# A change to a kernel

A Trainium2 kernel in Tile for eight cores. Each change is traced through the code before it is run; then its result is given, and at the end why.

## The inputs

From the reference program:

~~~python
kernel_name = 'mk_seq_postln_d1_jaxref_r8_88af9b'
_drawn_inputs = setup_float32
def setup_float32(seed: int=0):
    np.random.seed(seed)
    _w = jnp.asarray
    def _L0_attn_setup():
        import jax, jax.numpy as jnp
        import numpy as np
        N_HEADS = 16
        MODEL_DIM = 128
        INPUT_DIM = 128
        HEAD_DIM = MODEL_DIM // N_HEADS
        key = jax.random.key(0)
        k_x, k_wq, k_bq, k_wo, k_bo = jax.random.split(key, 5)
        B, S = (2, 256)
        x = jax.random.normal(k_x, (B, S, INPUT_DIM), dtype=jnp.float32)
        lim1 = 1.0 / np.sqrt(INPUT_DIM)
        w_qkv = jax.random.uniform(k_wq, (INPUT_DIM, 3 * MODEL_DIM), minval=-lim1, maxval=lim1, dtype=jnp.float32)
        b_qkv = jax.random.uniform(k_bq, (3 * MODEL_DIM,), minval=-lim1, maxval=lim1, dtype=jnp.float32)
        lim2 = 1.0 / np.sqrt(MODEL_DIM)
        w_out = jax.random.uniform(k_wo, (MODEL_DIM, MODEL_DIM), minval=-lim2, maxval=lim2, dtype=jnp.float32)
        b_out = jax.random.uniform(k_bo, (MODEL_DIM,), minval=-lim2, maxval=lim2, dtype=jnp.float32)
        return {'x': x, 'w_qkv': w_qkv, 'b_qkv': b_qkv, 'w_out': w_out, 'b_out': b_out}
    _L0_attn_in = _L0_attn_setup()
    def _L0_ffn_setup():
        import jax, jax.numpy as jnp
        import numpy as np
        D_MODEL, FF_DIM = (128, 256)
        N_SHARED, N_ROUTED, TOP_K = (1, 8, 2)
        BATCH, SEQ = (2, 256)
        key = jax.random.key(0)
        ks = jax.random.split(key, 8)
        init = lambda k, shape: jax.random.normal(k, shape, jnp.float32) * 0.02
        x = jax.random.normal(ks[0], (BATCH, SEQ, D_MODEL), jnp.float32)
        Wg = init(ks[1], (D_MODEL, N_ROUTED))
        Ws1 = init(ks[2], (D_MODEL, FF_DIM))
        Ws3 = init(ks[3], (D_MODEL, FF_DIM))
        Ws2 = init(ks[4], (FF_DIM, D_MODEL))
        We1 = init(ks[5], (N_ROUTED, D_MODEL, FF_DIM))
        We3 = init(ks[6], (N_ROUTED, D_MODEL, FF_DIM))
        We2 = init(ks[7], (N_ROUTED, FF_DIM, D_MODEL))
        return {'x': x, 'Wg': Wg, 'Ws1': Ws1, 'Ws3': Ws3, 'Ws2': Ws2, 'We1': We1, 'We3': We3, 'We2': We2}
    _L0_ffn_in = _L0_ffn_setup()
    _d = {'L0_attn_x': _L0_attn_in['x'], 'L0_attn_w_qkv': _L0_attn_in['w_qkv'], 'L0_attn_b_qkv': _L0_attn_in['b_qkv'], 'L0_attn_w_out': _L0_attn_in['w_out'], 'L0_attn_b_out': _L0_attn_in['b_out'], 'L0_ffn_Wg': _L0_ffn_in['Wg'], 'L0_ffn_Ws1': _L0_ffn_in['Ws1'], 'L0_ffn_Ws3': _L0_ffn_in['Ws3'], 'L0_ffn_Ws2': _L0_ffn_in['Ws2'], 'L0_ffn_We1': _L0_ffn_in['We1'], 'L0_ffn_We3': _L0_ffn_in['We3'], 'L0_ffn_We2': _L0_ffn_in['We2']}
    _x0 = _d['L0_attn_x']
    _d['L0_attn_x'] = jax.random.normal(jax.random.fold_in(jax.random.key(0), 1), (8, 512, 128), dtype=_x0.dtype)
    del _x0
    return _d
def setup_float32(seed=0):
    import zlib
    import numpy as np
    out = dict(_drawn_inputs(seed))
    spreads = {}
    factors = {'L0_attn_w_qkv': 3.569,
     'L0_attn_b_qkv': 6.055,
     'L0_attn_w_out': 3.353,
     'L0_ffn_Wg': 8.0,
     'L0_ffn_Ws1': 8.0,
     'L0_ffn_Ws3': 8.0,
     'L0_ffn_Ws2': 8.0,
     'L0_ffn_We1': 8.0,
     'L0_ffn_We3': 8.0,
     'L0_ffn_We2': 8.0}
    for name, (base, spread) in spreads.items():
        noise = np.random.default_rng([zlib.crc32(name.encode()), seed]).standard_normal(out[name].shape)
        drawn = base * np.exp(spread * noise) if base else spread * noise
        out[name] = jnp.asarray(drawn.astype(out[name].dtype))
    for name, factor in factors.items():
        out[name] = (out[name] * factor).astype(out[name].dtype)
    return out
def setup_inputs():
    return {k: jnp.asarray(v).astype(jnp.bfloat16) for k, v in setup_float32(0).items()}
~~~

## The kernel

This version passes the check below.

~~~python
import numpy as np
import ml_dtypes
import concourse.bass as bass
import concourse.tile as tile
from concourse import mybir
from concourse.replica_groups import get_cc_xor_peer_info
F32 = mybir.dt.float32
F16 = mybir.dt.float16
BF = mybir.dt.bfloat16
I32 = mybir.dt.int32
ALU = mybir.AluOpType
ACTF = mybir.ActivationFunctionType
AX = mybir.AxisListType
NP_BF = ml_dtypes.bfloat16
RS8 = float(1.0 / np.sqrt(8.0))
def input_shard_spec():
    return {"L0_attn_x": (("core_a", "core_b", "hbm"), None, None)}
def _consts():
    cf = np.zeros((128, 130), np.float32)
    cf[:, :128] = np.eye(128)
    for j in range(4):
        cf[32 * j + 16:32 * j + 24, 128] = 1.0
        cf[32 * j + 8:32 * j + 16, 129] = 1.0
    a10 = np.zeros((10, 128), np.float32)
    for j in range(4):
        for d in range(8):
            for a in range(3):
                a10[d, 32 * j + 8 * a + d] = 1.0
        a10[8, 32 * j + 24] = 1.0
        a10[9, 32 * j + 25] = 1.0
    sel = np.zeros((4, 128), np.float32)
    for g in range(4):
        sel[g, 32 * g:32 * g + 32] = 1.0
    r2 = np.zeros((2, 32), np.float32)
    r2[1, :16] = 1.0
    r2[0, 16:] = 1.0
    return cf, a10.astype(NP_BF), sel.astype(NP_BF), r2.astype(NP_BF)
def kernel(tc, ins, outs):
    nc = tc.nc
    x, out = ins["L0_attn_x"], outs[0]
    cf_np, a10_np, sel_np, r2_np = _consts()
    cf_d = nc.inline_tensor(cf_np)
    idb_d = nc.inline_tensor(np.eye(128).astype(NP_BF))
    a10_d = nc.inline_tensor(a10_np)
    sel_d = nc.inline_tensor(sel_np)
    r2_d = nc.inline_tensor(r2_np)
    import contextlib
    with contextlib.ExitStack() as st:
        cp = st.enter_context(tc.tile_pool(name="cp", bufs=1))
        wk = st.enter_context(tc.tile_pool(name="wk", bufs=3))
        ps = st.enter_context(tc.tile_pool(name="ps", bufs=1, space=bass.MemoryType.PSUM))
        def ct(shape, dt, name):
            return cp.tile(shape, dt, name=name)
        xs = ct([128, 4, 128], BF, "xs")
        nc.sync.dma_start(out=xs[:], in_=x[:, :, :].rearrange("b (t q) c -> t (b q) c", q=4))
        wqkv = ct([128, 384], BF, "wqkv")
        nc.scalar.dma_start(out=wqkv[:], in_=ins["L0_attn_w_qkv"][:, :])
        idb = ct([128, 128], BF, "idb")
        nc.sync.dma_start(out=idb[:], in_=idb_d[:, :])
        cf = ct([128, 130], F32, "cf")
        nc.scalar.dma_start(out=cf[:], in_=cf_d[:, :])
        idf = cf[:, 0:128]
        a10 = ct([10, 128], BF, "a10")
        nc.sync.dma_start(out=a10[:], in_=a10_d[:, :])
        sel = ct([4, 128], BF, "sel")
        nc.sync.dma_start(out=sel[:], in_=sel_d[:, :])
        bqk = ct([10, 32], BF, "bqk")
        bq_src = ins["L0_attn_b_qkv"][:].rearrange("(g a d) -> d a g", a=3, d=8)
        with nc.allow_non_contiguous_dma("tiny bias"):
            for a in range(2):
                nc.sync.dma_start(out=bqk[0:8, 16 * a:16 * a + 16], in_=bq_src[:, a, :])
            nc.sync.dma_start(out=bqk[8:10, :], in_=r2_d[:, :])
            bv = ct([4, 4, 8], BF, "bv")
            nc.sync.dma_start(
                out=bv[:],
                in_=ins["L0_attn_b_qkv"][:].rearrange("(c gi a d) -> gi c a d", c=4, a=3, d=8)[:, :, 2, :])
        wo = ct([128, 128], BF, "wo")
        nc.gpsimd.dma_start(out=wo[:], in_=ins["L0_attn_w_out"][:, :])
        bo = ct([128, 128], BF, "bo")
        nc.gpsimd.dma_start(out=bo[:], in_=ins["L0_attn_b_out"][:].partition_broadcast(128))
        wg = ct([128, 8], BF, "wg")
        nc.gpsimd.dma_start(out=wg[:], in_=ins["L0_ffn_Wg"][:, :])
        w1 = ct([128, 9, 256], BF, "w1")
        w3 = ct([128, 9, 256], BF, "w3")
        w2 = ct([128, 9, 2, 128], BF, "w2")
        nc.gpsimd.dma_start(out=w1[:, 0], in_=ins["L0_ffn_Ws1"][:, :])
        nc.gpsimd.dma_start(out=w3[:, 0], in_=ins["L0_ffn_Ws3"][:, :])
        nc.gpsimd.dma_start(out=w2[:, 0], in_=ins["L0_ffn_Ws2"][:, :].rearrange("(a f) d -> f a d", a=2))
        nc.gpsimd.dma_start(out=w1[:, 1:9], in_=ins["L0_ffn_We1"][:, :, :].rearrange("e d f -> d e f"))
        nc.gpsimd.dma_start(out=w3[:, 1:9], in_=ins["L0_ffn_We3"][:, :, :].rearrange("e d f -> d e f"))
        nc.gpsimd.dma_start(out=w2[:, 1:9].rearrange("f e a d -> f (e a) d"),
                            in_=ins["L0_ffn_We2"][:, :, :].rearrange("e (a f) d -> f (e a) d", a=2))
        G = ct([128, 8, 4, 128], BF, "G")
        nc.gpsimd.memset(G[:], 0.0)
        wo32 = ct([128, 128], F32, "wo32")
        nc.gpsimd.tensor_copy(wo32[:], wo[:])
        wg32 = ct([128, 8], F32, "wg32")
        nc.gpsimd.tensor_copy(wg32[:], wg[:])
        wrep = ct([128, 2, 16, 3, 8], BF, "wrep")
        wv4 = wqkv[:].rearrange("p (g a d) -> p g a d", a=3, d=8)
        for a in range(2):
            for r in range(3):
                nc.gpsimd.tensor_copy(wrep[:, a, :, r, :], wv4[:, :, a, :])
        xT = ct([128, 512], BF, "xT")
        xtp = ps.tile([128, 4, 128], BF, name="xtp", tag="qk")
        for q in range(4):
            nc.tensor.transpose(xtp[:, q, :], xs[:, q, :], idb[:])
        nc.vector.tensor_copy(xT[:].rearrange("c (t q) -> c q t", q=4), xtp[:])
        xb = ct([128, 4, 128], F32, "xb")
        nc.gpsimd.tensor_tensor(out=xb[:], in0=xs[:], in1=bo[:].unsqueeze(1).to_broadcast([128, 4, 128]), op=ALU.add)
        vaug = ct([128, 16, 4, 17], F16, "vaug")
        nc.gpsimd.memset(vaug[:, :, :, 8:9], 1.0)
        vp = ps.tile([128, 16, 4, 8], F32, name="vp", tag="sc", bufs=2)
        nc.tensor.matmul(vp[:], lhsT=sel[:], rhs=bv[:].unsqueeze(1).to_broadcast([4, 16, 4, 8]),
                         start=True, stop=False, skip_group_check=True)
        for h in range(16):
            for gi in range(4):
                nc.tensor.matmul(vp[32 * gi:32 * gi + 32, h], lhsT=xT[:, 32 * h:32 * h + 32],
                                 rhs=wqkv[:].rearrange("p (c g a d) -> p g c a d", c=4, a=3, d=8)[:, gi, :, 2, :],
                                 start=False, stop=(h == 15), skip_group_check=True)
        nc.vector.tensor_copy(vaug[:, :, :, 0:8], vp[:])
        nc.vector.tensor_tensor(out=vaug[:, :, :, 9:17], in0=vp[:], in1=vaug[:, :, :, 0:8], op=ALU.subtract)
        KT = ct([128, 4, 512], BF, "KT")
        QT = ct([128, 4, 512], BF, "QT")
        QT1 = ct([128, 4, 512], BF, "QT1")
        CP = [ct([128, 4, 128], BF, f"CP{i}") for i in range(2)]
        for t_ in CP:
            nc.gpsimd.memset(t_[:], 0.0)
        vals = ct([128, 4, 128], F32, "vals")
        def proj(J, a, pt):
            bsl = bqk[:, 16 * a:16 * a + 16]
            if a == 0:
                rhs = bsl.rearrange("p (gh qt) -> p qt gh", qt=4).unsqueeze(2).to_broadcast([10, 4, 32, 4])
                o = pt[:].rearrange("p (qt s gh) -> p qt s gh", qt=4, gh=4)
            else:
                rhs = bsl.unsqueeze(2).to_broadcast([10, 16, 32])
                o = pt[:].rearrange("p (g s) -> p g s", g=16)
            nc.tensor.matmul(o, lhsT=a10[:], rhs=rhs, start=True, stop=False, skip_group_check=True)
            for g in range(16):
                for j in range(4):
                    h = 4 * J + j
                    if a == 0:
                        oo = pt[32 * j:32 * j + 24].rearrange("p (qt s gh) -> p qt s gh", qt=4, gh=4)[:, g % 4, :, g // 4]
                    else:
                        oo = pt[32 * j:32 * j + 24, 32 * g:32 * g + 32]
                    nc.tensor.matmul(oo, lhsT=wrep[:, a, g].rearrange("p r d -> p (r d)"),
                                     rhs=xT[:, 32 * h:32 * h + 32],
                                     start=False, stop=True, skip_group_check=True)
        def build_qk(J):
            kp = ps.tile([128, 512], F32, name="kp", tag="qk")
            proj(J, 1, kp)
            hk = wk.tile([128, 512], BF, name="hk", tag="hk", bufs=2)
            nc.scalar.activation(hk[:], kp[:], ACTF.Copy, scale=cf[:, 129:130])
            nc.vector.tensor_tensor(out=KT[:, J], in0=kp[:], in1=hk[:], op=ALU.subtract)
            qp = ps.tile([128, 512], F32, name="qp", tag="qk")
            proj(J, 0, qp)
            hq = wk.tile([128, 512], BF, name="hq", tag="hk", bufs=2)
            nc.scalar.activation(hq[:], qp[:], ACTF.Copy, scale=cf[:, 128:129])
            nc.vector.tensor_tensor(out=QT1[:, J], in0=qp[:], in1=hq[:], op=ALU.subtract)
            cpt = CP[J % 2]
            for qt in range(4):
                for j in range(4):
                    mx = ps.tile([128, 512], F32, name="mx", tag="mx", bufs=2)
                    nc.tensor.matmul(mx[:], lhsT=QT1[32 * j:32 * j + 24, J, 128 * qt:128 * qt + 128],
                                     rhs=KT[32 * j:32 * j + 24, J], start=True, stop=True)
                    nc.vector.tensor_reduce(out=cpt[:, qt, 32 * j + 24:32 * j + 25], in_=mx[:],
                                            axis=AX.X, op=ALU.max, negate=True)
                nc.tensor.matmul(qp[:, 128 * qt:128 * qt + 128], lhsT=cpt[:, qt, :], rhs=idb[:],
                                 start=False, stop=True, skip_group_check=True)
            nc.vector.tensor_tensor(out=QT[:, J], in0=qp[:], in1=hq[:], op=ALU.subtract)
        def attend(J):
            acc = ps.tile([128, 4, 4, 17], F32, name="acc", tag="acc")
            first = True
            for jp in range(2):
                for c in range(4):
                    sc = ps.tile([128, 2, 512], F32, name="sc", tag="sc", bufs=2)
                    for i in range(2):
                        j = 2 * jp + i
                        nc.tensor.matmul(sc[:, i], lhsT=KT[32 * j:32 * j + 26, J, 128 * c:128 * c + 128],
                                         rhs=QT[32 * j:32 * j + 26, J], start=True, stop=True)
                    P = wk.tile([128, 2, 512], F16, name="P", tag="P", bufs=3)
                    nc.scalar.activation(P[:], sc[:], ACTF.Exp, scale=RS8)
                    for i in range(2):
                        j = 2 * jp + i
                        for qt in range(4):
                            nc.tensor.matmul(acc[:, qt, j, :], lhsT=P[:, i, 128 * qt:128 * qt + 128],
                                             rhs=vaug[:, 4 * J + j, c, :], start=first,
                                             stop=(c == 3), skip_group_check=True)
                            first = False
            a_sb = wk.tile([128, 4, 4, 17], F32, name="a_sb", tag="a_sb", bufs=2)
            nc.vector.tensor_copy(a_sb[:], acc[:])
            rec = wk.tile([128, 4, 4], F32, name="rec", tag="rec", bufs=2)
            nc.vector.reciprocal(rec[:], a_sb[:, :, :, 8])
            sm = wk.tile([128, 4, 4, 8], F32, name="sm", tag="sm", bufs=2)
            nc.vector.tensor_tensor(out=sm[:], in0=a_sb[:, :, :, 0:8], in1=a_sb[:, :, :, 9:17], op=ALU.add)
            nc.vector.tensor_tensor(out=vals[:, :, 32 * J:32 * J + 32].rearrange("p q (j d) -> p q j d", d=8),
                                    in0=sm[:], in1=rec[:].unsqueeze(3).to_broadcast([128, 4, 4, 8]), op=ALU.mult)
        for J in range(4):
            build_qk(J)
            attend(J)
        def layernorm(z, dst, tag):
            stt = wk.tile([128, 4, 6], F32, name="st" + tag, tag="st")
            mv = wk.tile([128, 4, 2], F32, name="mv" + tag, tag="mv")
            for q in range(4):
                nc.vector.bn_stats(out=stt[:, q, :], in_=z[:, q, :])
            for q in range(4):
                nc.vector.bn_aggr(out=mv[:, q, :], in_=stt[:, q, :])
            v = wk.tile([128, 4], F32, name="v" + tag, tag="lnv")
            nc.vector.tensor_scalar(out=v[:], in0=mv[:, :, 1], scalar1=1e-5, scalar2=None, op0=ALU.add)
            nv = wk.tile([128, 4], F32, name="nv" + tag, tag="lnnv")
            nc.vector.tensor_scalar(out=nv[:], in0=mv[:, :, 1], scalar1=1e-5, scalar2=-0.5, op0=ALU.add, op1=ALU.mult)
            yi = wk.tile([128, 4], I32, name="yi" + tag, tag="lnyi")
            nc.vector.tensor_scalar(out=yi[:], in0=v[:].bitcast(I32), scalar1=1, scalar2=None,
                                    op0=ALU.logical_shift_right)
            y = wk.tile([128, 4], F32, name="y" + tag, tag="lny")
            nc.vector.tensor_scalar(out=y[:].bitcast(I32), in0=yi[:], scalar1=-1, scalar2=0x5F3759DF,
                                    op0=ALU.mult, op1=ALU.add)
            t = wk.tile([128, 4], F32, name="t" + tag, tag="lnt")
            for _ in range(3):
                nc.vector.tensor_tensor(out=t[:], in0=y[:], in1=y[:], op=ALU.mult)
                nc.vector.tensor_tensor(out=t[:], in0=t[:], in1=nv[:], op=ALU.mult)
                nc.vector.scalar_tensor_tensor(out=y[:], in0=t[:], scalar=1.5, in1=y[:], op0=ALU.add, op1=ALU.mult)
            for q in range(4):
                nc.vector.tensor_scalar(out=dst[:, q, :], in0=z[:, q, :], scalar1=mv[:, q, 0:1],
                                        scalar2=y[:, q:q + 1], op0=ALU.subtract, op1=ALU.mult)
        vtp = ps.tile([128, 4, 128], F32, name="vtp", tag="mx", bufs=2)
        for q in range(4):
            nc.tensor.transpose(vtp[:, q, :], vals[:, q, :], idf)
        vT = ct([128, 4, 128], F32, "vT")
        nc.vector.tensor_copy(vT[:], vtp[:])
        aop = ps.tile([128, 4, 128], F32, name="aop", tag="mx", bufs=2)
        for q in range(4):
            nc.tensor.matmul(aop[:, q, :], lhsT=vT[:, q, :], rhs=wo32[:], start=True, stop=True)
        z1 = ct([128, 4, 128], F32, "z1")
        nc.vector.tensor_tensor(out=z1[:], in0=aop[:], in1=xb[:], op=ALU.add)
        x1 = ct([128, 4, 128], F32, "x1")
        layernorm(z1, x1, "a")
        x1p = ps.tile([128, 4, 128], F32, name="x1p", tag="mx", bufs=2)
        for q in range(4):
            nc.tensor.transpose(x1p[:, q, :], x1[:, q, :], idf)
        x1T = ct([128, 4, 128], F32, "x1T")
        x1Tb = ct([128, 4, 128], BF, "x1Tb")
        nc.vector.tensor_copy(x1Tb[:], x1p[:])
        nc.scalar.activation(x1T[:], x1p[:], ACTF.Copy)
        lg = ps.tile([128, 4, 8], F32, name="lg", tag="qk")
        for q in range(4):
            nc.tensor.matmul(lg[:, q, :], lhsT=x1T[:, q, :], rhs=wg32[:], start=True, stop=True)
        ge = ct([128, 4, 8], F32, "ge")
        nc.scalar.activation(ge[:], lg[:], ACTF.Exp, scale=-1.0)
        nc.vector.tensor_scalar(out=ge[:], in0=ge[:], scalar1=1.0, scalar2=None, op0=ALU.add)
        sg = ct([128, 4, 8], F32, "sg")
        nc.vector.reciprocal(sg[:], ge[:])
        top = ct([128, 4, 8], F32, "top")
        for q in range(4):
            nc.vector.max(out=top[:, q, :], in_=sg[:, q, :])
        den = ct([128, 4], F32, "den")
        nc.vector.tensor_tensor(out=den[:], in0=top[:, :, 0], in1=top[:, :, 1], op=ALU.add)
        rden = ct([128, 4], F32, "rden")
        nc.vector.reciprocal(rden[:], den[:])
        wsel = ct([128, 4, 8], F32, "wsel")
        wbf = ct([128, 4, 8], BF, "wbf")
        nc.vector.tensor_tensor(out=wsel[:], in0=sg[:], in1=top[:, :, 1:2].to_broadcast([128, 4, 8]), op=ALU.is_ge)
        nc.vector.tensor_tensor(out=wsel[:], in0=wsel[:], in1=sg[:], op=ALU.mult)
        nc.vector.tensor_tensor(out=wbf[:], in0=wsel[:], in1=rden[:].unsqueeze(2).to_broadcast([128, 4, 8]), op=ALU.mult)
        xw = [x1Tb]
        for e in range(8):
            wb = ps.tile([128, 4, 128], F32, name="wb", tag="mx", bufs=2)
            for q in range(4):
                nc.tensor.matmul(wb[:, q, :], lhsT=wbf[:, q, e:e + 1].to_broadcast([128, 128]), rhs=idb[:],
                                 start=True, stop=True)
            xe = ct([128, 4, 128], BF, f"xw{e}")
            nc.vector.tensor_tensor(out=xe[:], in0=wb[:], in1=x1Tb[:], op=ALU.mult)
            xw.append(xe)
        op = ps.tile([128, 4, 128], F32, name="op", tag="acc")
        first = True
        for e in range(9):
            for f in range(2):
                hp = ps.tile([128, 2, 512], F32, name="hp", tag="sc", bufs=2)
                nc.tensor.matmul(hp[:, 0], lhsT=w1[:, e, 128 * f:128 * f + 128],
                                 rhs=x1Tb[:].rearrange("p q t -> p (q t)"), start=True, stop=True)
                nc.tensor.matmul(hp[:, 1], lhsT=w3[:, e, 128 * f:128 * f + 128],
                                 rhs=xw[e][:].rearrange("p q t -> p (q t)"), start=True, stop=True)
                u = wk.tile([128, 512], BF, name="u", tag="u")
                nc.scalar.activation(u[:], hp[:, 0], ACTF.Silu)
                hh = wk.tile([128, 512], BF, name="hh", tag="hh")
                nc.vector.tensor_tensor(out=hh[:], in0=u[:], in1=hp[:, 1], op=ALU.mult)
                for q in range(4):
                    nc.tensor.matmul(op[:, q, :], lhsT=hh[:, 128 * q:128 * q + 128], rhs=w2[:, e, f, :],
                                     start=first, stop=(e == 8 and f == 1), skip_group_check=True)
                    first = False
        z2 = ct([128, 4, 128], F32, "z2")
        nc.vector.scalar_tensor_tensor(out=z2[:], in0=op[:], scalar=1.0 / 3.0, in1=x1[:], op0=ALU.mult, op1=ALU.add)
        layernorm(z2, G[:, 0], "b")
        with tc.collective(replica_groups=[list(range(8))], shared_outs=[G[:]], sems=1) as cc:
            (recv,) = cc.sems
            for arm in tc.SwitchCoreId([mybir.EngineType.Pool]):
                r = arm.logical % 8
                if r:
                    p = get_cc_xor_peer_info(arm.logical, r, node_id_4=arm.node_id_4)
                    cc.remote_dma(G[:, r], G[:, 0], remote_sem=recv, pid=p.peer_pid,
                                  routing_id=p.peer_routing_id, dma_engine_mask=p.peer_dma_mask)
                else:
                    tot = 0
                    for s in range(1, 8):
                        p = get_cc_xor_peer_info(arm.logical + s, s, node_id_4=arm.node_id_4)
                        tot += bin(p.peer_dma_mask).count("1")
                    cc.wait_entry_barrier(synchronizes=[G[:]])
                    cc.wait_inc(recv, tot, acquire=[G[:]])
        nc.sync.dma_start(out=out[:, :, :].rearrange("r (t q) d -> t r (q d)", q=4),
                          in_=G[:].rearrange("t r q d -> t r (q d)"))
~~~

## The check

Each version is built for the chip and then run in the instruction-level simulator with its race detector on. The run must end, and the outputs must be finite and agree with the reference within bounds. A version can fail by a data race, a semaphore race, a deadlock, NaN or inf, wrong values, a read of memory that it has not written, or a refusal by the build. The simulator fills memory that was never written with NaN and refuses most reads of bytes that still belong to an earlier tile. Tile gives a tile its slot at its first write; tiles of one tag take their slots in the order in which the code first writes them, while other ready work may be reordered; a deadlock over slots is found when the kernel is built. The race detector takes semaphore waits and drains, with what follows from them, as order. Queue order serves between TensorE's matmuls and transposes, except in the row-tile case below; on another engine it does not order a compute instruction's write after an earlier compute instruction's read, whatever the distance. It also counts as data races, when nothing orders them, two engines on one PSUM bank and 32-partition quadrant, reads included; two matmuls from different row tiles of one tiling mode into one bank and quadrant; and two Pool instructions in which different Q7 cores both read or both write the same 16 partitions, the cores being counted from each operand's start partition. A wait on an engine's compute instruction covers its earlier compute instructions. Most reads of SBUF or PSUM bytes last written under another tensor's name are refused, padding included.

## Change 1, to the kernel above

~~~diff
--- before.py
+++ after.py
@@ -75,58 +75,46 @@
                 out=bv[:],
                 in_=ins["L0_attn_b_qkv"][:].rearrange("(c gi a d) -> gi c a d", c=4, a=3, d=8)[:, :, 2, :])
         wo = ct([128, 128], BF, "wo")
-        nc.gpsimd.dma_start(out=wo[:], in_=ins["L0_attn_w_out"][:, :])
+        nc.sync.dma_start(out=wo[:], in_=ins["L0_attn_w_out"][:, :])
         bo = ct([128, 128], BF, "bo")
-        nc.gpsimd.dma_start(out=bo[:], in_=ins["L0_attn_b_out"][:].partition_broadcast(128))
+        nc.sync.dma_start(out=bo[:], in_=ins["L0_attn_b_out"][:].partition_broadcast(128))
         wg = ct([128, 8], BF, "wg")
-        nc.gpsimd.dma_start(out=wg[:], in_=ins["L0_ffn_Wg"][:, :])
+        nc.sync.dma_start(out=wg[:], in_=ins["L0_ffn_Wg"][:, :])
         w1 = ct([128, 9, 256], BF, "w1")
         w3 = ct([128, 9, 256], BF, "w3")
         w2 = ct([128, 9, 2, 128], BF, "w2")
-        nc.gpsimd.dma_start(out=w1[:, 0], in_=ins["L0_ffn_Ws1"][:, :])
-        nc.gpsimd.dma_start(out=w3[:, 0], in_=ins["L0_ffn_Ws3"][:, :])
-        nc.gpsimd.dma_start(out=w2[:, 0], in_=ins["L0_ffn_Ws2"][:, :].rearrange("(a f) d -> f a d", a=2))
-        nc.gpsimd.dma_start(out=w1[:, 1:9], in_=ins["L0_ffn_We1"][:, :, :].rearrange("e d f -> d e f"))
-        nc.gpsimd.dma_start(out=w3[:, 1:9], in_=ins["L0_ffn_We3"][:, :, :].rearrange("e d f -> d e f"))
-        nc.gpsimd.dma_start(out=w2[:, 1:9].rearrange("f e a d -> f (e a) d"),
+        nc.sync.dma_start(out=w1[:, 0], in_=ins["L0_ffn_Ws1"][:, :])
+        nc.sync.dma_start(out=w3[:, 0], in_=ins["L0_ffn_Ws3"][:, :])
+        nc.sync.dma_start(out=w2[:, 0], in_=ins["L0_ffn_Ws2"][:, :].rearrange("(a f) d -> f a d", a=2))
+        nc.sync.dma_start(out=w1[:, 1:9], in_=ins["L0_ffn_We1"][:, :, :].rearrange("e d f -> d e f"))
+        nc.sync.dma_start(out=w3[:, 1:9], in_=ins["L0_ffn_We3"][:, :, :].rearrange("e d f -> d e f"))
+        nc.sync.dma_start(out=w2[:, 1:9].rearrange("f e a d -> f (e a) d"),
                             in_=ins["L0_ffn_We2"][:, :, :].rearrange("e (a f) d -> f (e a) d", a=2))
-        G = ct([128, 8, 4, 128], BF, "G")
-        nc.gpsimd.memset(G[:], 0.0)
         wo32 = ct([128, 128], F32, "wo32")
+        wg32 = ct([128, 8], F32, "wg32")
+        vaug = ct([128, 16, 4, 32], F32, "vaug")
+        CP = [ct([128, 4, 128], BF, f"CP{i}") for i in range(2)]
+        for t_ in CP:
+            nc.gpsimd.memset(t_[:], 0.0)
+        nc.gpsimd.memset(vaug[:], 0.0)
+        nc.gpsimd.memset(vaug[:, :, :, 8:9], 1.0)
+        GROUPS = [[0, 1], [2, 3]]
+        G = [ct([128, 8, len(g), 128], BF, f"G{i}") for i, g in enumerate(GROUPS)]
         nc.gpsimd.tensor_copy(wo32[:], wo[:])
-        wg32 = ct([128, 8], F32, "wg32")
         nc.gpsimd.tensor_copy(wg32[:], wg[:])
-        wrep = ct([128, 2, 16, 3, 8], BF, "wrep")
-        wv4 = wqkv[:].rearrange("p (g a d) -> p g a d", a=3, d=8)
-        for a in range(2):
-            for r in range(3):
-                nc.gpsimd.tensor_copy(wrep[:, a, :, r, :], wv4[:, :, a, :])
+        xb = ct([128, 4, 128], F32, "xb")
+        nc.gpsimd.tensor_tensor(out=xb[:], in0=xs[:], in1=bo[:].unsqueeze(1).to_broadcast([128, 4, 128]), op=ALU.add)
+        for g_ in G:
+            nc.gpsimd.memset(g_[:], 0.0)
         xT = ct([128, 512], BF, "xT")
-        xtp = ps.tile([128, 4, 128], BF, name="xtp", tag="qk")
+        xtp = ps.tile([128, 4, 128], BF, name="xtp", tag="A")
         for q in range(4):
             nc.tensor.transpose(xtp[:, q, :], xs[:, q, :], idb[:])
         nc.vector.tensor_copy(xT[:].rearrange("c (t q) -> c q t", q=4), xtp[:])
-        xb = ct([128, 4, 128], F32, "xb")
-        nc.gpsimd.tensor_tensor(out=xb[:], in0=xs[:], in1=bo[:].unsqueeze(1).to_broadcast([128, 4, 128]), op=ALU.add)
-        vaug = ct([128, 16, 4, 17], F16, "vaug")
-        nc.gpsimd.memset(vaug[:, :, :, 8:9], 1.0)
-        vp = ps.tile([128, 16, 4, 8], F32, name="vp", tag="sc", bufs=2)
-        nc.tensor.matmul(vp[:], lhsT=sel[:], rhs=bv[:].unsqueeze(1).to_broadcast([4, 16, 4, 8]),
-                         start=True, stop=False, skip_group_check=True)
-        for h in range(16):
-            for gi in range(4):
-                nc.tensor.matmul(vp[32 * gi:32 * gi + 32, h], lhsT=xT[:, 32 * h:32 * h + 32],
-                                 rhs=wqkv[:].rearrange("p (c g a d) -> p g c a d", c=4, a=3, d=8)[:, gi, :, 2, :],
-                                 start=False, stop=(h == 15), skip_group_check=True)
-        nc.vector.tensor_copy(vaug[:, :, :, 0:8], vp[:])
-        nc.vector.tensor_tensor(out=vaug[:, :, :, 9:17], in0=vp[:], in1=vaug[:, :, :, 0:8], op=ALU.subtract)
         KT = ct([128, 4, 512], BF, "KT")
         QT = ct([128, 4, 512], BF, "QT")
-        QT1 = ct([128, 4, 512], BF, "QT1")
-        CP = [ct([128, 4, 128], BF, f"CP{i}") for i in range(2)]
-        for t_ in CP:
-            nc.gpsimd.memset(t_[:], 0.0)
-        vals = ct([128, 4, 128], F32, "vals")
+        vals = [ct([128, len(g), 128], F32, f"vals{i}") for i, g in enumerate(GROUPS)]
+        wv4 = wqkv[:].rearrange("p (g a d) -> p g a d", a=3, d=8)
         def proj(J, a, pt):
             bsl = bqk[:, 16 * a:16 * a + 16]
             if a == 0:
@@ -143,168 +131,215 @@
                         oo = pt[32 * j:32 * j + 24].rearrange("p (qt s gh) -> p qt s gh", qt=4, gh=4)[:, g % 4, :, g // 4]
                     else:
                         oo = pt[32 * j:32 * j + 24, 32 * g:32 * g + 32]
-                    nc.tensor.matmul(oo, lhsT=wrep[:, a, g].rearrange("p r d -> p (r d)"),
+                    nc.tensor.matmul(oo, lhsT=wv4[:, g, a, :].unsqueeze(1).to_broadcast([128, 3, 8]),
                                      rhs=xT[:, 32 * h:32 * h + 32],
                                      start=False, stop=True, skip_group_check=True)
+        NS = 32
         def build_qk(J):
-            kp = ps.tile([128, 512], F32, name="kp", tag="qk")
+            kp = ps.tile([128, 512], F32, name="kp", tag="A")
             proj(J, 1, kp)
             hk = wk.tile([128, 512], BF, name="hk", tag="hk", bufs=2)
             nc.scalar.activation(hk[:], kp[:], ACTF.Copy, scale=cf[:, 129:130])
             nc.vector.tensor_tensor(out=KT[:, J], in0=kp[:], in1=hk[:], op=ALU.subtract)
-            qp = ps.tile([128, 512], F32, name="qp", tag="qk")
+            qp = ps.tile([128, 512], F32, name="qp", tag="A")
             proj(J, 0, qp)
             hq = wk.tile([128, 512], BF, name="hq", tag="hk", bufs=2)
             nc.scalar.activation(hq[:], qp[:], ACTF.Copy, scale=cf[:, 128:129])
-            nc.vector.tensor_tensor(out=QT1[:, J], in0=qp[:], in1=hq[:], op=ALU.subtract)
             cpt = CP[J % 2]
+            for j in range(4):
+                mx = ps.tile([128, 4, NS], F32, name="mx", tag="B", bufs=2)
+                for qt in range(4):
+                    nc.tensor.matmul(mx[:, qt, :], lhsT=hq[32 * j:32 * j + 24, 128 * qt:128 * qt + 128],
+                                     rhs=KT[32 * j:32 * j + 24, J, 0:NS], start=True, stop=True)
+                nc.vector.tensor_reduce(out=cpt[:, :, 32 * j + 24], in_=mx[:],
+                                        axis=AX.X, op=ALU.max, negate=True)
             for qt in range(4):
-                for j in range(4):
-                    mx = ps.tile([128, 512], F32, name="mx", tag="mx", bufs=2)
-                    nc.tensor.matmul(mx[:], lhsT=QT1[32 * j:32 * j + 24, J, 128 * qt:128 * qt + 128],
-                                     rhs=KT[32 * j:32 * j + 24, J], start=True, stop=True)
-                    nc.vector.tensor_reduce(out=cpt[:, qt, 32 * j + 24:32 * j + 25], in_=mx[:],
-                                            axis=AX.X, op=ALU.max, negate=True)
                 nc.tensor.matmul(qp[:, 128 * qt:128 * qt + 128], lhsT=cpt[:, qt, :], rhs=idb[:],
                                  start=False, stop=True, skip_group_check=True)
             nc.vector.tensor_tensor(out=QT[:, J], in0=qp[:], in1=hq[:], op=ALU.subtract)
-        def attend(J):
-            acc = ps.tile([128, 4, 4, 17], F32, name="acc", tag="acc")
-            first = True
-            for jp in range(2):
-                for c in range(4):
-                    sc = ps.tile([128, 2, 512], F32, name="sc", tag="sc", bufs=2)
-                    for i in range(2):
-                        j = 2 * jp + i
-                        nc.tensor.matmul(sc[:, i], lhsT=KT[32 * j:32 * j + 26, J, 128 * c:128 * c + 128],
-                                         rhs=QT[32 * j:32 * j + 26, J], start=True, stop=True)
-                    P = wk.tile([128, 2, 512], F16, name="P", tag="P", bufs=3)
+        def build_v():
+            vp = ps.tile([128, 16, 4, 8], F32, name="vp", tag="sc", bufs=2)
+            nc.tensor.matmul(vp[:], lhsT=sel[:], rhs=bv[:].unsqueeze(1).to_broadcast([4, 16, 4, 8]),
+                             start=True, stop=False, skip_group_check=True)
+            for h in range(16):
+                for gi in range(4):
+                    nc.tensor.matmul(vp[32 * gi:32 * gi + 32, h], lhsT=xT[:, 32 * h:32 * h + 32],
+                                     rhs=wqkv[:].rearrange("p (c g a d) -> p g c a d", c=4, a=3, d=8)[:, gi, :, 2, :],
+                                     start=False, stop=(h == 15), skip_group_check=True)
+            nc.vector.tensor_copy(vaug[:, :, :, 0:8], vp[:])
+        def attend(J, gi):
+            qts = GROUPS[gi]
+            n = len(qts)
+            nq = 128 * n
+            q0 = 128 * qts[0]
+            W = 512 // nq
+            acc = ps.tile([128, 512], F32, name="acc", tag="acc")
+            for cc_ in range(4 // W):
+                Ps = []
+                for jp in range(2):
+                    sc = ps.tile([128, 2, W, nq], F32, name="sc", tag="sc", bufs=2)
+                    for w in range(W):
+                        c = cc_ * W + w
+                        for i in range(2):
+                            j = 2 * jp + i
+                            nc.tensor.matmul(sc[:, i, w, :], lhsT=KT[32 * j:32 * j + 26, J, 128 * c:128 * c + 128],
+                                             rhs=QT[32 * j:32 * j + 26, J, q0:q0 + nq], start=True, stop=True)
+                    P = wk.tile([128, 2, W, nq], F32, name="P", tag="P", bufs=4)
                     nc.scalar.activation(P[:], sc[:], ACTF.Exp, scale=RS8)
-                    for i in range(2):
-                        j = 2 * jp + i
-                        for qt in range(4):
-                            nc.tensor.matmul(acc[:, qt, j, :], lhsT=P[:, i, 128 * qt:128 * qt + 128],
-                                             rhs=vaug[:, 4 * J + j, c, :], start=first,
-                                             stop=(c == 3), skip_group_check=True)
-                            first = False
-            a_sb = wk.tile([128, 4, 4, 17], F32, name="a_sb", tag="a_sb", bufs=2)
-            nc.vector.tensor_copy(a_sb[:], acc[:])
-            rec = wk.tile([128, 4, 4], F32, name="rec", tag="rec", bufs=2)
-            nc.vector.reciprocal(rec[:], a_sb[:, :, :, 8])
-            sm = wk.tile([128, 4, 4, 8], F32, name="sm", tag="sm", bufs=2)
-            nc.vector.tensor_tensor(out=sm[:], in0=a_sb[:, :, :, 0:8], in1=a_sb[:, :, :, 9:17], op=ALU.add)
-            nc.vector.tensor_tensor(out=vals[:, :, 32 * J:32 * J + 32].rearrange("p q (j d) -> p q j d", d=8),
-                                    in0=sm[:], in1=rec[:].unsqueeze(3).to_broadcast([128, 4, 4, 8]), op=ALU.mult)
-        for J in range(4):
-            build_qk(J)
-            attend(J)
-        def layernorm(z, dst, tag):
-            stt = wk.tile([128, 4, 6], F32, name="st" + tag, tag="st")
-            mv = wk.tile([128, 4, 2], F32, name="mv" + tag, tag="mv")
-            for q in range(4):
+                    Ps.append(P)
+                for w in range(W):
+                    c = cc_ * W + w
+                    for j in range(4):
+                        nc.tensor.matmul(acc[32 * j:32 * j + 32, 0:nq], lhsT=vaug[:, 4 * J + j, c, :],
+                                         rhs=Ps[j // 2][:, j % 2, w, :], start=(c == 0),
+                                         stop=(c == 3), skip_group_check=True)
+            a_sb = wk.tile([128, nq], F32, name="a_sb", tag="a_sb", bufs=2)
+            nc.vector.tensor_copy(a_sb[:], acc[:, 0:nq])
+            tp = ps.tile([128, n, 4, 32], F32, name="tp", tag="B", bufs=2)
+            for k in range(n):
+                nc.tensor.transpose(tp[:, k].rearrange("p a b -> p (a b)"), a_sb[:, 128 * k:128 * k + 128], idf)
+            rec = wk.tile([128, n, 4], F32, name="rec", tag="rec", bufs=2)
+            nc.vector.reciprocal(rec[:], tp[:, :, :, 8])
+            nc.vector.tensor_tensor(out=vals[gi][:, :, 32 * J:32 * J + 32].rearrange("p q (j d) -> p q j d", d=8),
+                                    in0=tp[:, :, :, 0:8], in1=rec[:].unsqueeze(3).to_broadcast([128, n, 4, 8]), op=ALU.mult)
+        def layernorm(z, dst, n, iters):
+            def wt(nm, dt=F32):
+                return wk.tile([128, n], dt, name="ln" + nm, tag="ln" + nm)
+            stt = wk.tile([128, n, 6], F32, name="st", tag="st")
+            mv = wk.tile([128, n, 2], F32, name="mv", tag="mv")
+            for q in range(n):
                 nc.vector.bn_stats(out=stt[:, q, :], in_=z[:, q, :])
-            for q in range(4):
+            for q in range(n):
                 nc.vector.bn_aggr(out=mv[:, q, :], in_=stt[:, q, :])
-            v = wk.tile([128, 4], F32, name="v" + tag, tag="lnv")
+            v, nv, yi, y, t = wt("v"), wt("nv"), wt("yi", I32), wt("y"), wt("t")
             nc.vector.tensor_scalar(out=v[:], in0=mv[:, :, 1], scalar1=1e-5, scalar2=None, op0=ALU.add)
-            nv = wk.tile([128, 4], F32, name="nv" + tag, tag="lnnv")
-            nc.vector.tensor_scalar(out=nv[:], in0=mv[:, :, 1], scalar1=1e-5, scalar2=-0.5, op0=ALU.add, op1=ALU.mult)
-            yi = wk.tile([128, 4], I32, name="yi" + tag, tag="lnyi")
             nc.vector.tensor_scalar(out=yi[:], in0=v[:].bitcast(I32), scalar1=1, scalar2=None,
                                     op0=ALU.logical_shift_right)
-            y = wk.tile([128, 4], F32, name="y" + tag, tag="lny")
+            nc.vector.tensor_scalar(out=nv[:], in0=mv[:, :, 1], scalar1=1e-5, scalar2=-0.5, op0=ALU.add, op1=ALU.mult)
             nc.vector.tensor_scalar(out=y[:].bitcast(I32), in0=yi[:], scalar1=-1, scalar2=0x5F3759DF,
                                     op0=ALU.mult, op1=ALU.add)
-            t = wk.tile([128, 4], F32, name="t" + tag, tag="lnt")
-            for _ in range(3):
+            for _ in range(iters):
                 nc.vector.tensor_tensor(out=t[:], in0=y[:], in1=y[:], op=ALU.mult)
                 nc.vector.tensor_tensor(out=t[:], in0=t[:], in1=nv[:], op=ALU.mult)
                 nc.vector.scalar_tensor_tensor(out=y[:], in0=t[:], scalar=1.5, in1=y[:], op0=ALU.add, op1=ALU.mult)
-            for q in range(4):
+            for q in range(n):
                 nc.vector.tensor_scalar(out=dst[:, q, :], in0=z[:, q, :], scalar1=mv[:, q, 0:1],
                                         scalar2=y[:, q:q + 1], op0=ALU.subtract, op1=ALU.mult)
-        vtp = ps.tile([128, 4, 128], F32, name="vtp", tag="mx", bufs=2)
-        for q in range(4):
-            nc.tensor.transpose(vtp[:, q, :], vals[:, q, :], idf)
-        vT = ct([128, 4, 128], F32, "vT")
-        nc.vector.tensor_copy(vT[:], vtp[:])
-        aop = ps.tile([128, 4, 128], F32, name="aop", tag="mx", bufs=2)
-        for q in range(4):
-            nc.tensor.matmul(aop[:, q, :], lhsT=vT[:, q, :], rhs=wo32[:], start=True, stop=True)
-        z1 = ct([128, 4, 128], F32, "z1")
-        nc.vector.tensor_tensor(out=z1[:], in0=aop[:], in1=xb[:], op=ALU.add)
-        x1 = ct([128, 4, 128], F32, "x1")
-        layernorm(z1, x1, "a")
-        x1p = ps.tile([128, 4, 128], F32, name="x1p", tag="mx", bufs=2)
-        for q in range(4):
-            nc.tensor.transpose(x1p[:, q, :], x1[:, q, :], idf)
-        x1T = ct([128, 4, 128], F32, "x1T")
-        x1Tb = ct([128, 4, 128], BF, "x1Tb")
-        nc.vector.tensor_copy(x1Tb[:], x1p[:])
-        nc.scalar.activation(x1T[:], x1p[:], ACTF.Copy)
-        lg = ps.tile([128, 4, 8], F32, name="lg", tag="qk")
-        for q in range(4):
-            nc.tensor.matmul(lg[:, q, :], lhsT=x1T[:, q, :], rhs=wg32[:], start=True, stop=True)
-        ge = ct([128, 4, 8], F32, "ge")
-        nc.scalar.activation(ge[:], lg[:], ACTF.Exp, scale=-1.0)
-        nc.vector.tensor_scalar(out=ge[:], in0=ge[:], scalar1=1.0, scalar2=None, op0=ALU.add)
-        sg = ct([128, 4, 8], F32, "sg")
-        nc.vector.reciprocal(sg[:], ge[:])
-        top = ct([128, 4, 8], F32, "top")
-        for q in range(4):
-            nc.vector.max(out=top[:, q, :], in_=sg[:, q, :])
-        den = ct([128, 4], F32, "den")
-        nc.vector.tensor_tensor(out=den[:], in0=top[:, :, 0], in1=top[:, :, 1], op=ALU.add)
-        rden = ct([128, 4], F32, "rden")
-        nc.vector.reciprocal(rden[:], den[:])
-        wsel = ct([128, 4, 8], F32, "wsel")
-        wbf = ct([128, 4, 8], BF, "wbf")
-        nc.vector.tensor_tensor(out=wsel[:], in0=sg[:], in1=top[:, :, 1:2].to_broadcast([128, 4, 8]), op=ALU.is_ge)
-        nc.vector.tensor_tensor(out=wsel[:], in0=wsel[:], in1=sg[:], op=ALU.mult)
-        nc.vector.tensor_tensor(out=wbf[:], in0=wsel[:], in1=rden[:].unsqueeze(2).to_broadcast([128, 4, 8]), op=ALU.mult)
-        xw = [x1Tb]
-        for e in range(8):
-            wb = ps.tile([128, 4, 128], F32, name="wb", tag="mx", bufs=2)
-            for q in range(4):
-                nc.tensor.matmul(wb[:, q, :], lhsT=wbf[:, q, e:e + 1].to_broadcast([128, 128]), rhs=idb[:],
-                                 start=True, stop=True)
-            xe = ct([128, 4, 128], BF, f"xw{e}")
-            nc.vector.tensor_tensor(out=xe[:], in0=wb[:], in1=x1Tb[:], op=ALU.mult)
-            xw.append(xe)
-        op = ps.tile([128, 4, 128], F32, name="op", tag="acc")
-        first = True
-        for e in range(9):
-            for f in range(2):
-                hp = ps.tile([128, 2, 512], F32, name="hp", tag="sc", bufs=2)
-                nc.tensor.matmul(hp[:, 0], lhsT=w1[:, e, 128 * f:128 * f + 128],
-                                 rhs=x1Tb[:].rearrange("p q t -> p (q t)"), start=True, stop=True)
-                nc.tensor.matmul(hp[:, 1], lhsT=w3[:, e, 128 * f:128 * f + 128],
-                                 rhs=xw[e][:].rearrange("p q t -> p (q t)"), start=True, stop=True)
-                u = wk.tile([128, 512], BF, name="u", tag="u")
-                nc.scalar.activation(u[:], hp[:, 0], ACTF.Silu)
-                hh = wk.tile([128, 512], BF, name="hh", tag="hh")
-                nc.vector.tensor_tensor(out=hh[:], in0=u[:], in1=hp[:, 1], op=ALU.mult)
-                for q in range(4):
-                    nc.tensor.matmul(op[:, q, :], lhsT=hh[:, 128 * q:128 * q + 128], rhs=w2[:, e, f, :],
-                                     start=first, stop=(e == 8 and f == 1), skip_group_check=True)
-                    first = False
-        z2 = ct([128, 4, 128], F32, "z2")
-        nc.vector.scalar_tensor_tensor(out=z2[:], in0=op[:], scalar=1.0 / 3.0, in1=x1[:], op0=ALU.mult, op1=ALU.add)
-        layernorm(z2, G[:, 0], "b")
-        with tc.collective(replica_groups=[list(range(8))], shared_outs=[G[:]], sems=1) as cc:
-            (recv,) = cc.sems
-            for arm in tc.SwitchCoreId([mybir.EngineType.Pool]):
-                r = arm.logical % 8
-                if r:
-                    p = get_cc_xor_peer_info(arm.logical, r, node_id_4=arm.node_id_4)
-                    cc.remote_dma(G[:, r], G[:, 0], remote_sem=recv, pid=p.peer_pid,
-                                  routing_id=p.peer_routing_id, dma_engine_mask=p.peer_dma_mask)
+        def post(gi, tanh_form):
+            qts = GROUPS[gi]
+            n = len(qts)
+            nq = 128 * n
+            def gt(shape, dt, nm):
+                return ct(shape, dt, f"{nm}_{gi}")
+            vtp = ps.tile([128, n, 128], F32, name="vtp", tag="B", bufs=2)
+            for k in range(n):
+                nc.tensor.transpose(vtp[:, k, :], vals[gi][:, k, :], idf)
+            vT = gt([128, n, 128], F32, "vT")
+            nc.vector.tensor_copy(vT[:], vtp[:])
+            aop = ps.tile([128, n, 128], F32, name="aop", tag="B", bufs=2)
+            for k in range(n):
+                nc.tensor.matmul(aop[:, k, :], lhsT=vT[:, k, :], rhs=wo32[:], start=True, stop=True)
+            z1 = gt([128, n, 128], F32, "z1")
+            nc.vector.tensor_tensor(out=z1[:], in0=aop[:], in1=xb[:, qts[0]:qts[0] + n, :], op=ALU.add)
+            x1 = gt([128, n, 128], F32, "x1")
+            layernorm(z1, x1, n, 3)
+            x1p = ps.tile([128, n, 128], F32, name="x1p", tag="B", bufs=2)
+            for k in range(n):
+                nc.tensor.transpose(x1p[:, k, :], x1[:, k, :], idf)
+            x1T = gt([128, n, 128], F32, "x1T")
+            x1Tb = gt([128, n, 128], BF, "x1Tb")
+            nc.vector.tensor_copy(x1Tb[:], x1p[:])
+            nc.scalar.activation(x1T[:], x1p[:], ACTF.Copy)
+            lg = ps.tile([128, n, 8], F32, name="lg", tag="B", bufs=2)
+            for k in range(n):
+                nc.tensor.matmul(lg[:, k, :], lhsT=x1T[:, k, :], rhs=wg32[:], start=True, stop=True)
+            ge = gt([128, n, 8], F32, "ge")
+            nc.scalar.activation(ge[:], lg[:], ACTF.Exp, scale=-1.0)
+            nc.vector.tensor_scalar(out=ge[:], in0=ge[:], scalar1=1.0, scalar2=None, op0=ALU.add)
+            sg = gt([128, n, 8], F32, "sg")
+            nc.vector.reciprocal(sg[:], ge[:])
+            top = gt([128, n, 8], F32, "top")
+            for k in range(n):
+                nc.vector.max(out=top[:, k, :], in_=sg[:, k, :])
+            den = gt([128, n], F32, "den")
+            nc.vector.tensor_tensor(out=den[:], in0=top[:, :, 0], in1=top[:, :, 1], op=ALU.add)
+            rden = gt([128, n], F32, "rden")
+            nc.vector.reciprocal(rden[:], den[:])
+            wsel = gt([128, n, 8], F32, "wsel")
+            wbf = gt([128, n, 8], BF, "wbf")
+            nc.vector.tensor_tensor(out=wsel[:], in0=sg[:], in1=top[:, :, 1:2].to_broadcast([128, n, 8]), op=ALU.is_ge)
+            nc.vector.tensor_tensor(out=wsel[:], in0=wsel[:], in1=sg[:], op=ALU.mult)
+            nc.vector.tensor_tensor(out=wbf[:], in0=wsel[:], in1=rden[:].unsqueeze(2).to_broadcast([128, n, 8]), op=ALU.mult)
+            op = ps.tile([128, n, 128], F32, name="op", tag="A")
+            first = True
+            for e in range(9):
+                if e == 0:
+                    xe = x1Tb
                 else:
-                    tot = 0
-                    for s in range(1, 8):
-                        p = get_cc_xor_peer_info(arm.logical + s, s, node_id_4=arm.node_id_4)
-                        tot += bin(p.peer_dma_mask).count("1")
-                    cc.wait_entry_barrier(synchronizes=[G[:]])
-                    cc.wait_inc(recv, tot, acquire=[G[:]])
-        nc.sync.dma_start(out=out[:, :, :].rearrange("r (t q) d -> t r (q d)", q=4),
-                          in_=G[:].rearrange("t r q d -> t r (q d)"))
+                    wb = ps.tile([128, n, 128], F32, name="wb", tag="B", bufs=2)
+                    for k in range(n):
+                        nc.tensor.matmul(wb[:, k, :], lhsT=wbf[:, k, e - 1:e].to_broadcast([128, 128]), rhs=idb[:],
+                                         start=True, stop=True)
+                    xe = wk.tile([128, n, 128], BF, name="xe", tag="xe", bufs=3)
+                    nc.vector.tensor_tensor(out=xe[:], in0=wb[:], in1=x1Tb[:], op=ALU.mult)
+                for f in range(2):
+                    hp = ps.tile([128, 2, nq], F32, name="hp", tag="B", bufs=2)
+                    nc.tensor.matmul(hp[:, 0], lhsT=w1[:, e, 128 * f:128 * f + 128],
+                                     rhs=x1Tb[:].rearrange("p q t -> p (q t)"), start=True, stop=True)
+                    nc.tensor.matmul(hp[:, 1], lhsT=w3[:, e, 128 * f:128 * f + 128],
+                                     rhs=xe[:].rearrange("p q t -> p (q t)"), start=True, stop=True)
+                    u = wk.tile([128, nq], BF, name="u", tag="u")
+                    hh = wk.tile([128, nq], BF, name="hh", tag="hh")
+                    if tanh_form:
+                        th = wk.tile([128, nq], F32, name="th", tag="th")
+                        nc.scalar.activation(th[:], hp[:, 0], ACTF.Tanh, scale=0.5)
+                        nc.vector.scalar_tensor_tensor(out=u[:], in0=th[:], scalar=1.0, in1=hp[:, 0], op0=ALU.add, op1=ALU.mult)
+                    else:
+                        nc.scalar.activation(u[:], hp[:, 0], ACTF.Silu)
+                    nc.vector.tensor_tensor(out=hh[:], in0=u[:], in1=hp[:, 1], op=ALU.mult)
+                    for k in range(n):
+                        nc.tensor.matmul(op[:, k, :], lhsT=hh[:, 128 * k:128 * k + 128], rhs=w2[:, e, f, :],
+                                         start=first, stop=(e == 8 and f == 1), skip_group_check=True)
+                        first = False
+            z2 = gt([128, n, 128], F32, "z2")
+            nc.vector.scalar_tensor_tensor(out=z2[:], in0=op[:], scalar=(1.0 / 6.0 if tanh_form else 1.0 / 3.0),
+                                           in1=x1[:], op0=ALU.mult, op1=ALU.add)
+            layernorm(z2, G[gi][:, 0], n, 2)
+        def gather(gi):
+            g_ = G[gi]
+            qts = GROUPS[gi]
+            with tc.collective(replica_groups=[list(range(8))], shared_outs=[g_[:]], sems=1) as cc:
+                (recv,) = cc.sems
+                for arm in tc.SwitchCoreId([mybir.EngineType.Pool]):
+                    r = arm.logical % 8
+                    if r:
+                        p = get_cc_xor_peer_info(arm.logical, r, node_id_4=arm.node_id_4)
+                        cc.remote_dma(g_[:, r], g_[:, 0], remote_sem=recv, pid=p.peer_pid,
+                                      routing_id=p.peer_routing_id, dma_engine_mask=p.peer_dma_mask)
+                    else:
+                        tot = 0
+                        for s in range(1, 8):
+                            p = get_cc_xor_peer_info(arm.logical + s, s, node_id_4=arm.node_id_4)
+                            tot += bin(p.peer_dma_mask).count("1")
+                        cc.wait_entry_barrier(synchronizes=[g_[:]])
+                        cc.wait_inc(recv, tot, acquire=[g_[:]])
+            nc.sync.dma_start(
+                out=out[:, :, :].rearrange("r (t q) d -> t r q d", q=4)[:, :, qts[0]:qts[0] + len(qts), :].rearrange(
+                    "t r q d -> t r (q d)"),
+                in_=g_[:].rearrange("t r q d -> t r (q d)"))
+        build_qk(0)
+        build_v()
+        build_qk(1)
+        attend(0, 0)
+        build_qk(2)
+        attend(1, 0)
+        build_qk(3)
+        attend(2, 0)
+        attend(3, 0)
+        for gi in range(len(GROUPS)):
+            last = gi == len(GROUPS) - 1
+            post(gi, not last)
+            gather(gi)
+            if not last:
+                for J in range(4):
+                    attend(J, gi + 1)
~~~

### Trace

1. The diff, in order.
 - Weight loads `wo` to `w2` move from the gpsimd to the sync queue.
 - `vaug` becomes F32 [128,16,4,32], zeroed; the `CP` memsets move up; `G` becomes two tiles [128,8,2,128]; `wrep` goes; `xb` moves up.
 - `QT1` goes; `vals` becomes two tiles; `proj` takes `wv4[...].to_broadcast([128, 3, 8])` as lhsT.
 - `build_qk`: `mx` is [128,4,32], from `hq` and 32 keys.
 - `build_v` becomes a function; `attend(J, gi)` computes transposed accumulators with F32 P.
 - `layernorm` is sized by n; `post` and `gather` run per group; PSUM tags become A, B(2), sc(2), acc.

2. DMA loads. Every moved source and destination is BF, so there is no cast, which the Trainium skill's DMA page ties to GpSimd. The largest, `w2[:, 1:9]`, makes 128*16 = 2048 contiguous runs over 16 engines, far below 65,535 each. These close.

3. PSUM space. A: `xtp` 1 KiB, `kp`/`qp` 2 KiB, `op` 1 KiB, so one bank. B: `hp` is 2*256*4 = 2048 bytes and the others are smaller, so two banks. sc: 2*2*256*4 = 4096 bytes, two slots, four banks. acc: one bank. The total is 8, which fits exactly. SBUF: the largest additions are P 4*4 KiB and `vaug` 8 KiB; the tiles sum to well under 100 KiB.

4. Pool prologue. `vaug[:]` is zeroed, then `vaug[:, :, :, 8:9]` is set to 1. All Pool operands start at partition 0, so each core keeps its own partitions. `nc.vector.tensor_copy(vaug[:, :, :, 0:8], vp[:])` overwrites columns 0 to 7. Columns 9 to 31 hold zeros and not NaN, so a 32-wide lhsT is fully written. `xb` reads `xs` and `bo`, both loaded. Closed.

5. `proj` lhsT. Is the 3x8 step-0 view the same matrix as `wrep`? `wrep[:, a, g]` held three copies of `wv4[:, g, a, :]`; the broadcast view reads those eight columns three times, 24 columns in all, for an output of 24 partitions. `wbf[...].to_broadcast([128, 128])` is already a step-0 stationary operand and `wv4` an SBUF bf16 view. The values agree. That lhsT has two free dims is new, and nothing printed forbids it.

6. `mx` from `hq`. Mask `cf[:, 128]` is 1 on rows 32j+16..23, so `hq` holds bf16(Q) there and zero elsewhere. `KT = kp - hk`, with `hk` kept on rows 8..15: rows 16..23 are bf16(K). The product is hi·hi over 8 rows, as with a single-term score. `mx[:, qt, :]` takes N=32 at qt 0..3; 512 bytes, fully written. `tensor_reduce` over X gives [128,4], which matches `cpt[:, :, 32 * j + 24]`.
 Row tiles: j=0 and j=1 take separate slots of B; j=2 takes slot 0 only after the reduce of j=0 has read it, so PE waits on VectorE between row tiles in a bank. Closed.

7. A maximum over 32 of 512 keys: can the exponent overflow? Q and K elements have a standard deviation near sqrt(128*0.315²/3) ≈ 2.06, so an 8-long product has about 12 and after RS8 about 4.3. A true maximum above the sampled one by even 100 raw gives exp(35) ≈ 1.6e15, finite in F32, and P is now F32. The denominator includes the sampled maximum, so it is about 1 or more. The shift enters through K row 24 = 1 and Q row 24 = -max, the same for all keys of a query, and cancels in the division. No NaN follows.

8. `qp` accumulation. `proj(J, 0, qp)` starts with a full [128,512] `start=True` matmul; the later `cpt` matmuls add with `start=False`. No new start touches that bank before `QT` is formed, since `mx` lies in B. `hq` is read by ACT before, and Tile serializes same-bank accesses. QT rows are Q hi, Q hi, Q lo, against K hi, lo, hi. Closed.

9. `attend` scores. W=2, nq=256. `sc[:, i, w, :]`: each i is one 2 KiB bank, and j=2jp+i is fixed per bank, so both w writes come from one row tile. The `start=True` of w=1 clears bits, not the data of w=0. Trip cc_=0: jp 0 in slot 0, jp 1 in slot 1; cc_=1 reuses slot 0 after its Exp. Four P slots hold two trips. c = 0,1 and then 2,3.

10. `acc`. Four column tiles at 32j, K=128, M=32, N=256, both operands F32. `start=(c == 0)` occurs once per j. Does j=1's start clear j=0's bits? The Trainium skill's PSUM page gives the zero region as the bank times the quadrants written, and groups in different quadrants as independent. c=1..3 therefore add properly. One row-tile shape serves all. Only columns 0:256 are read, and all 128 rows are written. FP32 column tiling is not barred by the printed lines.

11. Back to queries. `tp[:, k]` receives the transpose of `a_sb[:, 128k:...]`, giving [query, 32j+d]; column 8 is the sum of P, 0:8 is P·V. The multiply has one PSUM input (`tp`) and SBUF `rec`. It writes `vals[gi]` columns 32J+8j+d. Keys: `vp` partition 32gi+s, chunk c matches KT column 128c+32gi+s. Correct.

12. `post`. `hp` now puts both halves in one bank: could ACT read half 0 while PE writes half 1? The writes precede the read in the code, and Tile serializes a same-bank pair of engines within a tensor. Then VectorE reads after `th` or `u`. `op` starts once at k=0; k=1 finds clear bits and overwrites. Tanh form: (tanh(x/2)+1)x = 2·silu, and 1/6 compensates. Each VectorE instruction has a single PSUM input. Two Newton steps leave an error near 5e-6, below bf16 output rounding.

13. Slot cycles. A: `xtp`, then `kp`, `qp` per J, then `op` twice. `qp(2)` waits for `mx(2)` in B, which follows `tp` of attend(0,0); that needs KT/QT of J=0, a B slot after the `mx` tiles of J=1, and `vp`, which needs `xT`. For post, `xe` has three slots and `wb` frees on its multiply. `op(0)` is read into `z2` before `op(1)`. `attend(J, 1)` uses persistent KT, QT and `vaug`. No cycle.

14. Two collectives. Each uses its own `G[gi]` and its own `cc.sems`. Seven senders write slots 1..7 of core 0; core 0 waits for `tot`, then its sync DMA reads with acquire. `G[1]` is zeroed on Pool long before and its slot 0 is written by `layernorm`. No Pool compute is needed after `gather(0)`, so a Pool wait there blocks no `attend`. How the entry barriers of successive collectives share counters is not printed; no fault is shown. Output slices `qts` 0..1 and 2..3 are disjoint, shape [128,8,256] on both sides.

15. Weighing. No certain fault was found. The riskiest new access is the four accumulation groups in the `acc` bank; quadrant-wise clearing with `start=(c == 0)` closes it. Residual doubts are the two-dim broadcast lhsT, F32 column tiles, and the second collective. The forecast is a pass.

Verdict before the run: it passes the check (chance of passing: 77 in 100).

### Result

The version was refused by the build.

~~~text
AssertionError: matmul: the stationary operand (lhsT) lowers to [[384, 128], [0, 3], [1, 8]], which must be a [K, M] pattern with exactly one free dimension (got 3 dims including the partition dim); slice or rearrange lhsT so its free dims merge (the compiler back end: "RHS AP can only have one free dimension")
~~~

## Trying a fix

The build refuses a stationary operand whose pattern is [[384, 128], [0, 3], [1, 8]]. The 384 is the row of `wqkv`, which `wv4` views; 128 is the partition count; [1, 8] is the eight columns of `wv4[:, g, a, :]`, and [0, 3] is `unsqueeze(1).to_broadcast([128, 3, 8])`. A step of 0 over three copies and a step of 1 over eight columns cannot merge into one free dimension. The changed lhsT line in `proj` sets this off, together with the removal of `wrep`. The repair has to supply 24 adjacent columns in memory, as `wrep[:, a, g]` did. Slicing alone cannot repeat the columns. The other broadcast lhsT, `wbf[:, k, e - 1:e].to_broadcast([128, 128])`, has one free dimension, and so has `vaug[:, 4 * J + j, c, :]`.

~~~diff
--- before.py
+++ after.py
@@ -116,4 +116,8 @@
         vals = [ct([128, len(g), 128], F32, f"vals{i}") for i, g in enumerate(GROUPS)]
         wv4 = wqkv[:].rearrange("p (g a d) -> p g a d", a=3, d=8)
+        wrep = ct([128, 2, 16, 3, 8], BF, "wrep")
+        for a in range(2):
+            for r in range(3):
+                nc.gpsimd.tensor_copy(wrep[:, a, :, r, :], wv4[:, :, a, :])
         def proj(J, a, pt):
             bsl = bqk[:, 16 * a:16 * a + 16]
@@ -132,5 +136,5 @@
                     else:
                         oo = pt[32 * j:32 * j + 24, 32 * g:32 * g + 32]
-                    nc.tensor.matmul(oo, lhsT=wv4[:, g, a, :].unsqueeze(1).to_broadcast([128, 3, 8]),
+                    nc.tensor.matmul(oo, lhsT=wrep[:, a, g].rearrange("p r d -> p (r d)"),
                                      rhs=xT[:, 32 * h:32 * h + 32],
                                      start=False, stop=True, skip_group_check=True)
~~~

In `wrep[:, a, g]` the three copies of eight columns are adjacent, so r and d merge into one free dimension of 24. Six Pool copies fill all of `wrep` before `proj` reads it, all from partition 0, and it adds 1536 bytes per partition. PSUM stays at eight banks. What the refusal may have hidden is the F32 column-tile matmuls into `acc` and the second collective; neither shows a fault in the printed lines, so a pass is the likelier end. Chance of passing: 77 in 100.

The patched version failed with a semaphore race.

~~~text
concourse.bass_interp.WorkerRaceCondition: Worker process crashed during simulation: 6 (exit code 1)
Worker 6 raised bass_rust.SemaphoreRace: Pool (I-1454) waits for semaphore $255 monotonic_255 >= 16, which can be met by core 5 (I-1448) (incremented it to 2), core 7 (I-1448) (incremented it to 4), core 2 (I-1448) (incremented it to 6), core 4 (I-1448) (incremented it to 8), core 6 (I-1448) (incremented it to 10), core 1 (I-1448) (incremented it to 12), core 0 (I-1448) (incremented it to 14), core 3 (I-1448) (incremented it to 16) and also by core 7 (I-1448) (incremented it to 4), core 2 (I-1448) (incremented it to 6), core 4 (I-1448) (incremented it to 8), core 6 (I-1448) (incremented it to  [cut]
~~~

### A second try, on top of the first

The lhsT refusal is gone; it had hidden another fault. On core 5, Pool (I-1454) waits for semaphore $255 >= 16, which eight increments of 2 from (I-1448), one per core, fill. The second list starts at core 7's 4, without core 5's 2, and is cut; the replacement is likely a signal of the second collective. `gather(1)` guards `G[1]`, and the sends of `gather(0)` go only to core 0. So no other core except core 0 learns that core 5 has passed its first wait, and the second entry signals of the rest are ordered neither after that wait nor after the increments it counts. The added `gather(gi)` in the loop sets this off. A repair has to stop a later signal from replacing a first one. One entry barrier does so: both `post` calls fill halves of one `G`, and one gather follows.

~~~diff
--- before.py
+++ after.py
@@ -100,11 +100,10 @@
         nc.gpsimd.memset(vaug[:, :, :, 8:9], 1.0)
         GROUPS = [[0, 1], [2, 3]]
-        G = [ct([128, 8, len(g), 128], BF, f"G{i}") for i, g in enumerate(GROUPS)]
+        G = ct([128, 8, 4, 128], BF, "G")
         nc.gpsimd.tensor_copy(wo32[:], wo[:])
         nc.gpsimd.tensor_copy(wg32[:], wg[:])
         xb = ct([128, 4, 128], F32, "xb")
         nc.gpsimd.tensor_tensor(out=xb[:], in0=xs[:], in1=bo[:].unsqueeze(1).to_broadcast([128, 4, 128]), op=ALU.add)
-        for g_ in G:
-            nc.gpsimd.memset(g_[:], 0.0)
+        nc.gpsimd.memset(G[:], 0.0)
         xT = ct([128, 512], BF, "xT")
         xtp = ps.tile([128, 4, 128], BF, name="xtp", tag="A")
@@ -309,8 +308,7 @@
             nc.vector.scalar_tensor_tensor(out=z2[:], in0=op[:], scalar=(1.0 / 6.0 if tanh_form else 1.0 / 3.0),
                                            in1=x1[:], op0=ALU.mult, op1=ALU.add)
-            layernorm(z2, G[gi][:, 0], n, 2)
-        def gather(gi):
-            g_ = G[gi]
-            qts = GROUPS[gi]
+            layernorm(z2, G[:, 0, qts[0]:qts[0] + n, :], n, 2)
+        def gather():
+            g_ = G
             with tc.collective(replica_groups=[list(range(8))], shared_outs=[g_[:]], sems=1) as cc:
                 (recv,) = cc.sems
@@ -329,6 +327,5 @@
                         cc.wait_inc(recv, tot, acquire=[g_[:]])
             nc.sync.dma_start(
-                out=out[:, :, :].rearrange("r (t q) d -> t r q d", q=4)[:, :, qts[0]:qts[0] + len(qts), :].rearrange(
-                    "t r q d -> t r (q d)"),
+                out=out[:, :, :].rearrange("r (t q) d -> t r (q d)", q=4),
                 in_=g_[:].rearrange("t r q d -> t r (q d)"))
         build_qk(0)
@@ -344,6 +341,6 @@
             last = gi == len(GROUPS) - 1
             post(gi, not last)
-            gather(gi)
             if not last:
                 for J in range(4):
                     attend(J, gi + 1)
+        gather()
~~~

One collective leaves no second entry signal to meet the first wait, and its send, count and output DMA have the shapes of the version that passed. The two `layernorm` calls write disjoint halves of `G[:, 0]`, both before the send, and the bytes of `G` stay 8 KiB per partition. The split attention and both `post` forms remain. What is left is risk in the values, from 32 sampled keys and two Newton steps, or a race that this stop hid. Chance of passing: 88 in 100.

The patched version passed the check.

The run confirms that both faults are gone for the check; the patched version was not run on a chip. One entry barrier cures the race, but adds more order than needed: the first group's send and output now wait for the second group, and the split `G` and early gather are given up. The forecast of the first try, "neither shows a fault in the printed lines", was false for the second collective. Try 1 wrote that the repair "has to supply 24 adjacent columns in memory"; the message asks only for one free dimension, so 24 columns at one constant positive step would meet it. That try 2's replacement was a second-collective signal was a guess at cut text; the pass with one collective fits it but does not prove it. No hunk was tested alone.

## Why change 1 failed

Two free dims of more than one element each merge only when the outer step equals the inner extent times the inner step. In the broadcast view that would have to be 8, and the outer step is that of a repeat, so nothing merges. The rule itself comes from the build's message. Before the change, `wrep[:, a, g]` had step 8 for r and step 1 for d, which protected the operand.

The second fault has a rule of its own. For a wait for at least a count, another core's increment that it did not count is safe only when ordered after the wait or after the increments that it counted. Receiving sends at core 0 gives neither order to another core's later entry signal. Nor does `cc.wait_inc` itself hold core 0's Pool: by default it executes nothing. Before the change there was one collective, so no later entry signal existed.

On a chip. The build refuses this version, so no program exists and nothing reaches a chip.

The trace in hindsight. Step 5 went wrong. It wrote "That lhsT has two free dims is new, and nothing printed forbids it", closing on the absence of a rule after checking values only. Its support, `wbf[...].to_broadcast([128, 128])`, is no precedent: a single element repeated 128 times is one free dim of step 0.

The passing code offered a hint. It built a threefold copy of the weights and flattened it with `rearrange("p r d -> p (r d)")`, and every other lhsT in it also reduces to one free dim. The view of `wqkv` that ends in `[:, gi, :, 2, :]` has more, and it appears only as rhs.

Step 15 named this operand as a doubt but ranked the `acc` bank above it.

Step 14 saw that "How the entry barriers of successive collectives share counters is not printed", and then closed with "no fault is shown". The second run showed the race there. The question to ask was what orders each core's second entry signal after every other core's first wait, or after the increments which that wait counts; with all sends going to core 0, nothing does. Its remark that a Pool wait blocks no `attend` is a different question and does not answer this one.

Step 8 also slipped in saying that ACT reads `hq`: ACT reads `qp` and writes `hq`. Nothing in the failures turns on it.

The patched version passed with the F32 column tiles, the 32 sampled keys and the two Newton steps of the last `layernorm` in place, so those doubts did not decide the check.

To carry over. When a change replaces a materialised matmul weight tile by a broadcast view, write out the lhsT's step and count pairs and check that its free dims merge into one; a step-0 repeat outside a run of several elements does not merge. When it splits one collective into two, find what orders each core's second entry signal after the other cores' first waits, or after the increments that those waits count; separate buffers and receive semaphores do not.
